# A change to a kernel

A Trainium2 kernel in raw Bass. Each change is traced through the code before it is run; then its result is given, and at the end why.

## The inputs

From the reference program:

~~~python
kernel_name = 'mk_xattn_ffn_d1_seqx_r8_f8f17d'
~~~

The reference program's inputs, by name, type and shape:

~~~text
x: float32 [2, 256, 256]
ctx_512: float32 [2, 512, 64]
L0_xattn_Wq: float32 [2048, 256]
L0_xattn_w_kc_q: float32 [16, 128, 192]
L0_xattn_w_kc_kv: float32 [16, 128, 64]
L0_xattn_W_qr: float32 [16, 192, 64]
L0_xattn_W_kr: float32 [16, 64, 64]
L0_xattn_Wo: float32 [256, 2048]
L0_ffn_gate_weight: float32 [32, 256]
L0_ffn_e_score_correction_bias: float32 [32]
L0_ffn_w1: float32 [32, 128, 256]
L0_ffn_w3: float32 [32, 128, 256]
L0_ffn_w2: float32 [32, 256, 128]
L0_ffn_ws1: float32 [128, 256]
L0_ffn_ws3: float32 [128, 256]
L0_ffn_ws2: float32 [256, 128]
~~~

## The kernel

This version passes the check below. Parts that the changes do not touch are left out, as marked.

~~~python
from contextlib import ExitStack
import numpy as np
import concourse.bass as bass
from concourse import mybir
ALU = mybir.AluOpType
ACT = mybir.ActivationFunctionType
AX = mybir.AxisListType
F32 = mybir.dt.float32
F32R = mybir.dt.float32r
U32 = mybir.dt.uint32
BF16 = mybir.dt.bfloat16
P = 128
B, S, D = 2, 256, 256
L, DC = 512, 64
H, K, R, CQ = 16, 128, 64, 192
T = B * S
TT = T // P
ND = D // P
LC = L // P
HALF = CQ // 2
E, G, GE, TOPG, TOPK, I = 32, 4, 8, 2, 4, 128
SCALE = 2.5
EPS = 1e-5
HG = 4
NG = H // HG
NPG = HG // 2
NP = H // 2
NQT = 3
TAIL = 2 * HALF - P
REST = HALF - TAIL
WM = HG * (D + CQ)
WG = NPG * NQT * P + NPG * P
WN = HG * (DC + D)
WGRP = WM + WG + WN
TILES = H * B * (S // P)
TPG = TILES // NG
WE = 2 * ND * I + D
# ... lines 38 to 51 left out
GRPS = TILES // 4
QR, PR = 3, 4
LOOK, ALAG, CLAG = 2, 5, 7
PACE = 3
BY_V = (1, 3)
def build(nc, x, ctx_kv, w_attn, w_gate, gate_bias, w_exp, rope_q, rope_x, rope_kv, ident_in, iota_in, w_sh, moe_c, iota_t, xn_dram, y_dram, out):
    with ExitStack() as stack:
        def sb(name, shape, dt=F32):
            return stack.enter_context(nc.sbuf_tensor(name, shape, dt))
        def sem(name):
            return stack.enter_context(nc.semaphore(name))
        x_sb = sb("x_sb", [P, TT, D])
        xn = sb("xn", [P, TT, D])
        xnT = sb("xnT", [P, 2, ND, T], F32R)
        nmat = sb("nmat", [P, NP, D])
# ... lines 67 to 72 left out
        ctT = sb("ctT", [P, NP, T])
# ... lines 74 to 76 left out
        ident = sb("ident", [P, P])
        iota = sb("iota", [P, E])
        gateT = sb("gateT", [P, ND, E])
# ... lines 80 to 84 left out
        nmax = sb("nmax", [P, TILES])
        psum_e = sb("psum_e", [P, TILES])
        rsum = sb("rsum", [P, TILES])
# ... lines 88 to 95 left out
        masked = sb("masked", [P, TT, E])
# ... lines 97 to 113 left out
        eo = sb("eo", [P, E], U32)
        place = sb("place", [P, NK], U32)
        placef = sb("placef", [P, 3, NK])
        wsum = sb("wsum", [P, TT, 3])
        wslot = sb("wslot", [P, DIR])
        tokf = sb("tokf", [P, DIR])
        shift = sb("shift", [P, TT, 1])
        empty = sb("empty", [BLK, 2 * NU])
        epsc = sb("epsc", [P, 1])
        warm = sb("warm", [P, 2])
        early = ExitStack()
        def sb_early(name, shape, dt=F32):
            return early.enter_context(nc.sbuf_tensor(name, shape, dt))
        wring = sb_early("wring", [P, 2 * WGRP])
        msplit = sb_early("msplit", [P, SPL_M * 2 * WE], F32R)
        abuf = sb_early("abuf", [P, 2, 2 * NQT, T])
        roped = sb_early("roped", [P, NPG, NQT, T])
        qsp = sb_early("qsp", [P, QR, 2, T], F32R)
        gmat = sb_early("gmat", [P, NPG, NQT, P])
        early.close()
        wall = sb("wall", [P, E * WE])
        bank = [stack.enter_context(nc.psum_tensor(f"bank{i}", [P, 512], F32)) for i in range(8)]
        shared = bank[0:2]
        s_ps = bank[2:5]
        t_ps = bank[5:7]
        pv_ps = bank[7]
        r_ps = bank[3:5]
# ... lines 141 to 147 stand in the diff
        rank_ps = bank[6][:, 0:TT * E]
        base_ps = bank[3][:, 0:E]
        incl_ps = bank[3][0:E, E:2 * E]
        eo_ps = bank[4][0:E, 0:E]
        cnt_ps = bank[7][0:E, 0:E]
        inv_ps = bank[7][0:BLK, 0:2 * NU]
        xt_ps = bank[3]
        hu_ps = bank[0:2]
        gt_ps = bank[6]
        acc_ps = (bank[4], bank[7])
        sw_ps = bank[7][0:BLK, D:D + 2 * DIR]
        yu_ps = (bank[2], bank[5])
        def half_of(g):
            return (g % 2) * WGRP
        def wq(g, i, dc):
            a = half_of(g) + i * (D + CQ) + dc * P
            return wring[:, a:a + P]
        def wkcq(g, i):
            a = half_of(g) + i * (D + CQ) + D
            return wring[:, a:a + CQ]
        def wqrT(g, j, k):
            a = half_of(g) + WM + (j * NQT + k) * P
            return wring[:, a:a + P]
        def wkrT(g, j):
            a = half_of(g) + WM + NPG * NQT * P + j * P
            return wring[:, a:a + P]
        def wkv(g, i):
            a = half_of(g) + WM + WG + i * DC
            return wring[:, a:a + DC]
        def woT(g, i):
            a = half_of(g) + WM + WG + HG * DC + i * D
            return wring[:, a:a + D]
        m_v = msplit[:, 0:2 * ND * NPG * NQT * P].rearrange("p (s d j k n) -> p s d j k n", s=2, d=ND, j=NPG, k=NQT)
        moe = kvtab[:, :, :, :].rearrange("p n a c -> p (n a c)")
        rt_flat = rtmp[:, :, :].rearrange("p a t -> p (a t)")
# ... lines 183 to 189 stand in the diff
        ones = xnT[:, :, :, :].rearrange("p a d t -> p (a d t)")
        one_both = ones[:, 0:2 * T].rearrange("p (s i e) -> p s i e", s=2, e=E)
        hot_both = ct_flat[:, 4 * T:6 * T].rearrange("p (s i e) -> p s i e", s=2, e=E)
        one_r = ones[:, 2 * T:4 * T].rearrange("p (i r) -> p i r", r=BLK)
        sel_b = ct_flat[:, 3 * T:4 * T]
        eleft = eq_v[:, 0:TT * E].rearrange("p (t e) -> p t e", t=TT)
        xg = rope[:, :, :, :].rearrange("p k a s -> p (k a) s")
        xTu = nmat[:, 0:XS, :].rearrange("p r (d q) -> p r d q", d=ND)
        yu = nmat[:, XS:XS + YS, :]
        kv_flat = kv[:, :, :].rearrange("p n c -> p (n c)")
        su = kv_flat[:, 0:2 * I].rearrange("p (r n) -> p r n", r=2)
        gu = kv_flat[:, 2 * I:4 * I].rearrange("p (r n) -> p r n", r=2)
        gTu = ctmp[:, :, :].rearrange("p a s -> p (a s)")[:, 0:GS * P].rearrange("p (r n) -> p r n", r=GS)
        one_hot = kdup[:, :, :].rearrange("p a t -> p (a t)").rearrange("p (r i t) -> p r i t", r=2, i=2)
        yd = xnT[:, :, :, :].rearrange("p a d t -> p (a d t)").rearrange("p (r i a d) -> p r i a d", r=2, i=2, a=2)
        tokens = rt_flat[:, 2 * T:3 * T]
        w_both = ct_flat[:, 6 * T:6 * T + 2 * NK * DIR].rearrange("p (s i e) -> p s i e", s=2, e=DIR)
        y4 = ctT[:, :, :].rearrange("p n t -> p (n t)").rearrange("p (t k d) -> p t k d", t=TT, k=TOPK)
        iota_both = moe[:, C_OV:C_EX].rearrange("p (s e) -> p s e", s=2)
        iota_ex, diag_e = moe[:, C_EX:C_DG], moe[0:E, C_DG:C_END]
        lower, ones_e, iota_b = moe[:, C_LT:C_ONE], moe[:, C_ONE:C_IOTA], moe[:, C_IOTA:C_PAD]
        pad_row, val_row = moe[:, C_PAD:C_VAL], moe[:, C_VAL:C_TS]
        tri_s, tri_i = moe[0:E, C_TS:C_TI], moe[0:E, C_TI:C_OV]
        rope_turn = pT[:, PR - 1, 0:2, :]
        probs = [prob[:, 0, :], prob[:, 1, :], prob[:, 2, :], xn[:, 0:2, :].rearrange("p t d -> p (t d)")]
        wide = xn[:, 2:4, :].rearrange("p t (s m) -> p t s m", s=2)
        def f(ap):
            return ap.bitcast(F32)
        d_x = sem("d_x"); d_kv = sem("d_kv"); d_const = sem("d_const"); d_rope = sem("d_rope"); d_turn = sem("d_turn"); d_gate = sem("d_gate")
        d_wm = [[sem(f"d_wm{i}_{j}") for j in range(HG)] for i in range(2)]
        d_wg = [sem(f"d_wg{i}") for i in range(2)]
        d_wn = [sem(f"d_wn{i}") for i in range(2)]
        d_ws = sem("d_ws")
        d_sh = sem("d_sh"); d_moe = sem("d_moe"); d_xn = [sem(f"d_xn{i}") for i in range(TT)]
        d_xg = [sem(f"d_xg{i}") for i in range(XG)]; d_yu = [sem(f"d_yu{i}") for i in range(YS // 2)]
        d_y4 = [sem(f"d_y4{i}") for i in range(TT * TOPK)]
        d_out = sem("d_out")
        chain_v = sem("chain_v")
        chain_p = sem("chain_p")
        ln_std = sem("ln_std"); ln_mv = sem("ln_mv"); ln_xn = sem("ln_xn")
        kv_roped = sem("kv_roped")
        xT_mm = sem("xT_mm"); xT_hi = sem("xT_hi"); xT_lo = sem("xT_lo")
        kT_mm = sem("kT_mm"); kT_hi = sem("kT_hi"); kT_lo = sem("kT_lo")
        wk_full = sem("wk_full"); wk_out = sem("wk_out"); m_lo = sem("m_lo")
        rope_a = sem("rope_a"); rope_p = sem("rope_p")
        q_lo = sem("q_lo")
        s_mm = sem("s_mm"); s_max = sem("s_max"); s_exp = sem("s_exp"); s_inv = sem("s_inv")
        t_mm = sem("t_mm"); t_out = sem("t_out"); t_outv = sem("t_outv")
        r_mm = sem("r_mm"); s_wide = sem("s_wide"); pv_mm = sem("pv_mm"); c_half = sem("c_half"); c_sum = sem("c_sum")
# ... lines 239 to 245 stand in the diff
        base_mm = sem("base_mm"); cmp_done = sem("cmp_done"); eo_mm = sem("eo_mm"); eo_done = sem("eo_done")
        one_done = sem("one_done"); r_done = sem("r_done")
        inv_mm = sem("inv_mm"); idx_done = sem("idx_done")
        placed = sem("placed")
        xt_mm = sem("xt_mm"); xt_ev = sem("xt_ev"); hu_mm = sem("hu_mm"); su_done = sem("su_done"); gu_done = sem("gu_done")
        gt_mm = sem("gt_mm"); gt_ev = sem("gt_ev"); yu_mm = sem("yu_mm"); yu_ev = sem("yu_ev")
        fill_in = sem("fill_in"); q_own = sem("q_own"); q_swap = sem("q_swap"); q_hi = sem("q_hi")
        d_iota = sem("d_iota"); w_one = sem("w_one"); sw_mm = sem("sw_mm"); sw_done = sem("sw_done")
        acc_end = sem("acc_end"); oh_done = sem("oh_done"); yd_hi = sem("yd_hi"); acc_mm = sem("acc_mm")
        fin = sem("fin")
        PLAN = [
            {0: "-G1", 1: "-C1 -z1", 2: "M0", 3: "M1", 4: "-P0 -P1 -P2 A0", 6: "B0", 7: "C0 G0", 8: "M2 M3", 9: "A1 G1", 10: "B1 R0 R1 R2", 11: "C1", 13: "N0", 15: "P0 P1 P2"},
            {0: "-N1", 3: "M0 M1", 6: "A0 B0 M2", 7: "G0 M3 C0", 9: "z0 A1 B1", 10: "R0 R1 R2", 11: "C1", 12: "G1", 14: "P0 P1", 15: "P2 N0"},
            {1: "-N1", 2: "M0", 3: "M1", 6: "A0 B0", 7: "M2 C0", 8: "G0 M3", 10: "A1 B1", 11: "R0 R1 R2 C1", 13: "N0", 14: "G1", 15: "N1"},
            {0: "-P0 -P1 -P2", 2: "O0 O1 O2 O3", 8: "O4", 11: "S0", 15: "O5 O6"},
        ]
        def steps(t):
            g = t // TPG
            for s in PLAN[g].get(t % TPG, "").split():
                yield (g, s[1], int(s[2])) if s[0] == "-" else (g + 1, s[0], int(s[1]))
        PROLOGUE = [(0, s[0], int(s[1])) for s in "W6 M0 M1 W1 X0 M2 E0 W1 A0 x0 B0 C0 z0 M3 G0 K0 N0 R0 N1 R1 R2 A1 B1".split()]
        SEQ = PROLOGUE + [s for t in range(TILES) for s in steps(t)]
        USED = [s for s in SEQ if s[1] in "MGABCN" or (s[1] in "RP" and s[2] == NQT - 1)]
        USE = {s: u for u, s in enumerate(USED)}
        BY_DVE = [(NPG * g + i, "xyz".index(kind)) for g, kind, i in SEQ if kind in "xyz"]
        BY_POOL = [(p, k) for p in range(NP) for k in range(NQT) if (p, k) not in BY_DVE]
        AHEAD = ((0, "A", 0), (0, "C", 0), (0, "C", 1))
        ALONE = (0, "B", 0)
        TURNED = [s for s in USED if s[1] in "ABC" and s not in AHEAD and s != ALONE]
        OWN_BANK = {(0, "M", 2): 2, (0, "M", 3): 3, (0, "C", 0): 4, (0, "B", 1): 5}
        SHARED = [s for s in USED if s not in OWN_BANK]
        def work(u):
            s = USED[u]
            return bank[OWN_BANK[s]] if s in OWN_BANK else shared[SHARED.index(s) % 2]
        def out_count(u):
            return len([s for s in USED[:u + 1] if s not in AHEAD])
        def use(g, kind, i):
            return USE[g, kind, i]
        N_DONE = [max(use(g, kind, i) for kind, i in (("N", 1), ("M", HG - 1), ("G", 1))) + 1 for g in range(NG)]
        Q_DONE = [[max(use(g, kind, j) for kind in "ABC") + 1 for j in range(NPG)] for g in range(NG)]
        def await_out(eng, t):
            n, r = divmod(t, 4)
            k = len([i for i in range(r + 1) if i in BY_V])
            if r + 1 > k or n:
                eng.wait_ge(t_out, (4 - len(BY_V)) * n + r + 1 - k)
            if k or (n and BY_V):
                eng.wait_ge(t_outv, len(BY_V) * n + k)
        def m_parts(u, i):
            src = work(u)[:, 0:ND * CQ].rearrange("p (d a n) -> p d a n", d=ND, a=2)
# ... lines 295 to 321 left out
        def _(sp):
            sp.dma_start(x_sb[:, :, :], x).then_inc(d_x, 16)
            def load_group(g, part):
                if part[0] == "m":
                    a, n, s = int(part[1]) * (D + CQ), D + CQ, d_wm[g % 2][int(part[1])]
# ... lines 327 to 330 left out
            sp.dma_start(ident[:, :], ident_in).then_inc(d_const, 16)
# ... lines 332 to 341 left out
            sp.dma_start(gateT[:, :, :], w_gate).then_inc(d_gate, 16)
# ... lines 343 to 346 left out
            for g in range(2, NG):
# ... lines 348 to 353 left out
            for n, end in enumerate((WGRP, 2 * WGRP, 2 * WGRP + SPL_M * 2 * WE, 2 * WGRP + SPL_M * 2 * WE + 4 * NQT * T)):
                if n == 0:
                    sp.wait_ge(wk_full, N_DONE[NG - 2])
                elif n == 1:
                    sp.wait_ge(wk_full, N_DONE[NG - 1])
                elif n == 2:
                    sp.wait_ge(wk_full, max(*Q_DONE[NG - 1], N_DONE[NG - 1]))
# ... lines 361 to 365 left out
            sp.wait_ge(q_lo, NP)
# ... lines 367 to 370 left out
            sp.wait_ge(s_mm, TILES)
# ... lines 372 to 388 left out
        def _(pe):
# ... lines 390 to 396 left out
            def first_turned(u):
                m_hi, m_low = m_v[:, 0, :, 0, 0, :], m_v[:, 1, :, 0, 0, :]
                pe.wait_ge(wk_out, out_count(use(0, "M", 1)))
                for dc in range(ND):
                    pe.wait_ge(xT_hi, dc + 1)
                    pe.matmul(work(u)[:, :], m_hi[:, dc, :], xnT[:, 0, dc, :], start=(dc == 0), stop=False)
                pe.wait_ge(m_lo, 2)
                for dc in range(ND):
                    pe.matmul(work(u)[:, :], m_low[:, dc, :], xnT[:, 0, dc, :], start=False, stop=False)
                for dc in range(ND):
                    pe.wait_ge(xT_lo, dc + 1)
                    mm = pe.matmul(work(u)[:, :], m_hi[:, dc, :], xnT[:, 1, dc, :], start=False, stop=(dc == ND - 1))
                mm.then_inc(wk_full, 1)
            def bank_free(u):
                n = SHARED.index(USED[u]) if USED[u] in SHARED else 0
                if USED[u] == (0, "B", 1):
                    pe.wait_ge(kT_lo, 2)
                if n >= 2:
# ... lines 415 to 421 left out
                    else:
                        pe.wait_ge(wk_out, out_count(use(g, kind, i)))
                        if kind in "ABC" and (g, kind, i) != ALONE:
                            pe.wait_ge(q_swap, TURNED.index((g, kind, i)) + 1)
            def step(g, kind, i):
# ... lines 427 to 429 left out
                if kind == "M":
                    pe.wait_ge(d_wm[g % 2][i], 16 * (g // 2 + 1))
                    for dc in range(ND):
                        mm = pe.matmul(work(u)[:, dc * CQ:(dc + 1) * CQ], wq(g, i, dc), wkcq(g, i),
# ... lines 434 to 440 left out
                elif kind == "N":
                    pe.wait_ge(d_wn[g % 2], 16 * (g // 2 + 1))
                    for k in range(2):
                        mm = pe.matmul(work(u)[k * DC:(k + 1) * DC, 0:D], wkv(g, 2 * i + k), woT(g, 2 * i + k),
                                       start=True, stop=True)
                    mm.then_inc(wk_full, 1)
                elif kind in "ABC":
# ... lines 448 to 452 left out
                    for dc in range(ND):
                        mm = split3(work(u)[:, :], m_v[:, 0, dc, i, k, :], m_v[:, 1, dc, i, k, :],
                                    xnT[:, 0, dc, :], xnT[:, 1, dc, :], dc == 0, dc == ND - 1)
                    mm.then_inc(wk_full, 1)
                elif kind in "RP":
                    j = "RP".index(kind)
                    u = use(g, kind, 2)
                    if i == 0:
                        bank_free(u)
                        pe.wait_ge(wk_out, out_count(use(g, "G", j)))
                    await_roped(pe, NPG * g + j, i)
                    if i < 2:
                        pe.matmul(work(u)[i * R:(i + 1) * R, :], gmat[:, j, i, i * R:(i + 1) * R], roped[:, j, i, :],
                                  start=True, stop=False, skip_group_check=True)
                    else:
                        pe.matmul(work(u)[:, :], gmat[:, j, i, :], roped[:, j, i, :],
                                  start=False, stop=True, skip_group_check=True).then_inc(wk_full, 1)
                elif kind == "W":
                    fill(i)
                elif kind == "X":
                    pe.wait_ge(d_const, 16)
                    for tt in range(TT):
                        pe.wait_ge(ln_xn, tt + 1)
                        for dc in range(ND):
                            mm = pe.transpose(t_ps[dc][:, tt * P:(tt + 1) * P], xn[:, tt, dc * P:(dc + 1) * P], ident[:, :])
                    mm.then_inc(xT_mm, 1)
                elif kind == "K":
                    pe.wait_ge(kv_roped, 1)
                    for n in range(B * LC):
                        mm = pe.transpose(t_ps[n // LC][:, (n % LC) * P:(n % LC + 1) * P],
                                          kvr[:, n, :, :].rearrange("p a c -> p (a c)"), ident[:, :])
                    mm.then_inc(kT_mm, 1)
                elif kind == "O":
                    pe.wait_ge(wk_out, out_count(len(USED) - 1))
# ... lines 487 to 497 stand in the diff
                                  start=False, stop=False, skip_group_check=True)
            def scores(t):
                n, hh, st = t // 4, (t // 2) % 2, t % 2
                p, b = divmod(n, 2)
                pe.wait_ge(q_lo, p + 1)
                if t == 0:
                    pe.wait_ge(kT_lo, 2)
                    pe.wait_ge(m_lo, HG)
                if t >= 3:
                    pe.wait_ge(s_exp, t - 2)
                q = qsp[:, p % QR, hh, b * S + st * P:b * S + (st + 1) * P]
                pe.matmul(s_ps[t % 3][:, :], q, kdup[:, 0, b * L:(b + 1) * L], start=True, stop=False)
                pe.matmul(s_ps[t % 3][:, :], q, kdup[:, 1, b * L:(b + 1) * L], start=False, stop=True) \
                  .then_inc(s_mm, 1)
            def transposes(t):
                pe.wait_ge(s_exp, t + 1)
                if t == 0:
                    pe.wait_ge(wk_out, out_count(use(0, "B", 1)))
                    pe.wait_ge(q_swap, TURNED.index((0, "B", 1)) + 1)
                if t >= 2:
                    await_out(pe, t - 2)
                for lc in range(LC):
                    mm = pe.transpose(t_ps[t % 2][:, lc * P:(lc + 1) * P], probs[t % 4][:, lc * P:(lc + 1) * P],
                                      ident[:, :])
                mm.then_inc(t_mm, 1)
            def quotients(n):
                pe.wait_ge(s_wide, n + 1)
                for st in range(2):
                    mm = pe.transpose(pv_ps[:, S + st * P:S + (st + 1) * P], wide[:, n % 2, st, :], ident[:, :])
                mm.then_inc(r_mm, 1)
            def attend(n):
                b = n % 2
                await_out(pe, 4 * n + 3)
                if n >= 1:
                    pe.wait_ge(c_sum, n)
                for lc in range(LC):
                    for hh in range(2):
                        mm = pe.matmul(pv_ps[hh * DC:(hh + 1) * DC, 0:S], kvr[:, b * LC + lc, 0, :],
                                       pT[:, (2 * n + hh) % PR, lc, :], start=(lc == 0), stop=(lc == LC - 1))
                        if lc == LC - 1:
                            mm.then_inc(pv_mm, 1)
            pe.wait_ge(fill_in, 1)
            for s in PROLOGUE:
                step(*s)
            pe.wait_ge(kT_lo, 2)
            for t in range(LOOK):
                scores(t)
            for t in range(TILES):
                if t % 2 == 0:
                    for u in range(t + LOOK, min(t + LOOK + 2, TILES)):
                        if u == LOOK + 1:
                            for s in steps(0):
                                step(*s)
                        scores(u)
                n, late = divmod(t - ALAG, 4)
                if late == 0 and n >= 0:
                    attend(n)
                if late == 1 and n >= 0:
                    quotients(n)
                if t >= 1:
                    for s in steps(t):
                        step(*s)
                if t % 2 == 0:
# ... lines 561 to 575 stand in the diff
                        mm = pe.transpose(bank_of[k][:, (dc * 2 + tt % 2) * P:(dc * 2 + tt % 2 + 1) * P],
                                          rows[:, tt, dc * P:(dc + 1) * P], ident[:, :])
                mm.then_inc(signal, 1)
# ... lines 579 to 590 stand in the diff
                    mm = pe.matmul(sw_ps, f(one_r[:, k, :]), w_both[:, :, k, :], start=(k == 0), stop=(k == NK - 1))
                mm.then_inc(sw_mm, 1)
            def combine(p):
                pe.wait_ge(yu_ev, NG_U // 2 + p + 1)
                pe.wait_ge(oh_done, p + 1)
                for i in range(2):
                    for hl in range(2):
                        for tt in range(TT):
                            mm = pe.matmul(acc_ps[tt // 2][:, (tt % 2) * D:(tt % 2 + 1) * D],
                                           one_hot[:, p % 2, i, tt * P:(tt + 1) * P], yd[:, p % 2, i, hl, :],
                                           start=(p == 0 and i == 0 and hl == 0 and tt % 2 == 0), stop=False, skip_group_check=True)
                mm.then_inc(acc_mm, 1)
            def combine_last(p):
                pe.wait_ge(yu_ev, NG_U // 2 + p + 1)
                pe.wait_ge(oh_done, p + 1)
                for tt in range(TT):
                    for i in range(2):
                        for hl in range(2):
                            mm = pe.matmul(acc_ps[tt // 2][:, (tt % 2) * D:(tt % 2 + 1) * D],
                                           one_hot[:, p % 2, i, tt * P:(tt + 1) * P], yd[:, p % 2, i, hl, :],
                                           start=False, stop=(i == 1 and hl == 1 and tt % 2 == 1), skip_group_check=True)
                    if tt % 2 == 1:
                        mm.then_inc(acc_end, 1)
            def x_rows(j):
                if j >= 1:
                    pe.wait_ge(xt_ev, j)
                for u in (2 * j, 2 * j + 1):
                    pe.wait_ge(d_xg[u % XG], 16 * (u // XG + 1))
                    for dc in range(ND):
                        mm = pe.transpose(xt_ps[:, (u % 2 * ND + dc) * P:(u % 2 * ND + dc + 1) * P],
                                          xg[:, u % XG, dc * P:(dc + 1) * P], ident[:, :])
                mm.then_inc(xt_mm, 1)
            def hidden(j):
# ... lines 624 to 626 left out
                for u in (2 * j, 2 * j + 1):
                    for dc in range(ND):
                        for s, w in enumerate((over_w[u], u * WE)):
                            mm = pe.matmul(hu_ps[j % 2][s * BLK:(s + 1) * BLK, (u % 2) * 2 * I:(u % 2 + 1) * 2 * I],
                                           xTu[:, u % XS, dc, s * BLK:(s + 1) * BLK],
                                           wall[:, bass.ds(w + dc * 2 * I, 2 * I)], start=(dc == 0), stop=(dc == ND - 1))
                mm.then_inc(hu_mm, 1)
            def g_rows(j):
# ... lines 635 to 637 left out
                for i in range(2):
                    mm = pe.transpose(gt_ps[:, i * P:(i + 1) * P], gu[:, i, :], ident[:, :])
                mm.then_inc(gt_mm, 1)
            def out_rows(j):
                pe.wait_ge(gt_ev, j + 1)
                if j == 0:
                    pe.wait_ge(sh_sum, TT)
                if j >= 2:
                    pe.wait_ge(yu_ev, j - 1)
                for u in (2 * j, 2 * j + 1):
                    for s, w in enumerate((over_w[u], u * WE)):
                        mm = pe.matmul(yu_ps[j % 2][s * BLK:(s + 1) * BLK, (u % 2) * D:(u % 2 + 1) * D],
                                       gTu[:, u % GS, s * BLK:(s + 1) * BLK],
                                       wall[:, bass.ds(w + 2 * ND * I, D)], start=True, stop=True)
                mm.then_inc(yu_mm, 1)
            def shared_hidden(w, signal):
                for dc in range(ND):
                    a = dc * 2 * I + w * I
                    mm = pe.matmul(sh_ps[w][:, :], w_shared[:, a:a + I], xT_f[:, dc, :], start=(dc == 0), stop=(dc == ND - 1))
                mm.then_inc(signal, 1)
            def shared_out(k):
                for tt in range(2 * k, 2 * k + 2):
                    mm = pe.matmul(sy_ps[k][:, (tt % 2) * D:(tt % 2 + 1) * D], sh_g[:, tt * P:(tt + 1) * P],
                                   w_shared[:, 2 * ND * I:2 * ND * I + D], start=True, stop=True)
                mm.then_inc(sh_mm, 1)
            for k in range(TT // 2):
                pe.wait_ge(x1_done, k + 1)
                rows_T(k, r_ps, x_sb, y_mm)
# ... lines 666 to 674 stand in the diff
                rows_T(k, n_ps, xn, n_mm)
            keep_busy(4)
            pe.wait_ge(n_ev, TT // 2)
            pe.wait_ge(d_sh, 16)
            shared_hidden(0, sh1_mm)
            pe.wait_ge(const_b, 1)
            pe.wait_ge(em_done, 1)
            for tt in range(TT):
                mm = pe.matmul(cnt_ps, emask[:, tt, :], ones_b[:, 0:E], start=(tt == 0), stop=(tt == TT - 1))
            mm.then_inc(cnt_mm, 1)
            for tt in range(TT - 1):
                pe.matmul(rank_ps[:, (tt + 1) * E:], ones_b[:, :],
                          emask[:, tt, :].unsqueeze(1).to_broadcast([P, TT - 1 - tt, E]),
                          start=(tt == 0), stop=False, skip_group_check=True)
            mm = pe.matmul(rank_ps, lower_b[:, :], emask[:, :, :].rearrange("p t e -> p (t e)"), start=False, stop=True,
                           skip_group_check=True)
            mm.then_inc(rank_mm, 1)
            pe.matmul(base_ps, ones_e[0:E, 0:1].to_broadcast([E, P]), diag_e, start=True, stop=False, skip_group_check=True)
            pe.wait_ge(ov_done, 1)
            pe.matmul(base_ps, over[0:E, 2, 0:1].to_broadcast([E, P]), tri_s, start=False, stop=True, skip_group_check=True) \
              .then_inc(base_mm, 1)
            pe.matmul(incl_ps, tri_i, over[0:E, 2, :], start=True, stop=True).then_inc(base_mm, 1)
            pe.wait_ge(cmp_done, 1)
            pe.matmul(eo_ps, ones_e[0:E, :], found[0:E, :], start=True, stop=True).then_inc(eo_mm, 1)
            shared_hidden(1, sh3_mm)
            pe.wait_ge(eo_done, 1)
# ... lines 701 to 738 left out
        def _(act):
            act.wait_ge(ln_mv, TT)
            act.activation(std[:, 0:TT, 0], mv[:, 0:TT, 1], ACT.Sqrt, bias=epsc[:, :]).then_inc(ln_std, 1)
            def step(g, kind, i):
# ... lines 743 to 747 left out
                if kind == "M":
# ... lines 749 to 753 left out
                    act.copy(parts[-1][0], parts[-1][2]).then_inc(wk_out, 1)
                elif kind == "G":
                    if g >= 1:
                        act.wait_ge(wk_full, use(g - 1, "RP"[i], 2) + 1)
                    act.copy(gmat[:, i, :, :].rearrange("p k n -> p (k n)"), work(u)[:, 0:NQT * P]).then_inc(wk_out, 1)
                elif kind == "N":
                    act.copy(nmat[:, NPG * g + i, :], work(u)[:, 0:D]).then_inc(wk_out, 1)
                elif kind in "ABC":
# ... lines 762 to 769 left out
                    act.copy(abuf[0:TAIL, i, NQT + k, :], work(u)[TAIL:P, :]).then_inc(wk_out, 1)
                elif kind in "RP" and i == NQT - 1:
# ... lines 772 to 777 left out
                    act.copy(qsp[R:P, p % QR, 1, :], work(u)[R:P, :]).then_inc(wk_out, 1)
                elif kind == "E":
                    act.activation(warm[:, 0:1], epsc[:, :], ACT.Exp)
                elif kind == "X":
                    act.wait_ge(xT_mm, 1)
                    for dc in range(ND):
                        act.copy(xnT[:, 0, dc, :], t_ps[dc][:, :]).then_inc(xT_hi, 1)
# ... lines 785 to 801 left out
            def quotient_rows(n):
                act.wait_ge(r_mm, n + 1)
                if n >= 2:
                    act.wait_ge(c_sum, n - 1)
                act.copy(ctmp[:, n % 2, :], pv_ps[:, S:2 * S]).then_inc(c_half, 1)
            for s in PROLOGUE:
                step(*s)
            for t in range(LOOK):
                exps(t)
            for t in range(TILES):
                if t % 2 == 0:
                    for u in range(t + LOOK, min(t + LOOK + 2, TILES)):
# ... lines 814 to 817 left out
                for s in steps(t):
                    step(*s)
# ... lines 820 to 823 left out
            for n in range((TILES - 1 - CLAG) // 4 + 1, GRPS):
                quotient_rows(n)
            act.activation(warm[:, 1:2], epsc[:, :], ACT.Sqrt)
            for k in range(TT // 2):
                act.wait_ge(o_mm, k + 1)
                act.copy(x_sb[:, 2 * k:2 * k + 2, :].rearrange("p t d -> p (t d)"), o_ps[k][:, :]).then_inc(x1_done, 1)
            for k in range(TT // 2):
                act.wait_ge(y_mm, k + 1)
                act.copy(xraw_T[:, :, k * 2 * P:(k + 1) * 2 * P], r_ps[k][:, :].rearrange("p (d q) -> p d q", d=ND)).then_inc(y_fa, 1)
# ... lines 833 to 839 left out
            act.activation(sc[:, :, :], sfc[:, :, :], ACT.Sigmoid).then_inc(lg_sc, 1)
# ... lines 841 to 843 left out
            for k in range(TT // 2):
                act.wait_ge(n_mm, k + 1)
                act.copy(xT_f[:, :, k * 2 * P:(k + 1) * 2 * P], n_ps[k][:, :].rearrange("p (d q) -> p d q", d=ND)).then_inc(n_ev, 1)
# ... lines 847 to 872 left out
            def weighted_high(p):
# ... lines 874 to 878 left out
                for i in range(2):
                    last = act.activation(yd[:, p % 2, i, 0, :], yu_ps[j % 2][:, i * D:(i + 1) * D], ACT.Copy,
# ... lines 881 to 892 left out
        def _(dve):
# ... lines 894 to 927 left out
            def step(g, kind, i):
                if kind == "M":
                    u = use(g, kind, i)
                    dve.wait_ge(wk_out, out_count(u))
                    for n, (hi, lo, src) in enumerate(m_parts(u, i)):
                        last = dve.tensor_tensor(lo, src, f(hi), ALU.subtract)
                    last.then_inc(m_lo, 1)
                elif kind in "ABC" and (g, kind, i) not in AHEAD and (g, kind, i) != ALONE:
                    k, n = "ABC".index(kind), TURNED.index((g, kind, i))
                    dve.wait_ge(q_own, n + 1)
                    if g >= 1:
                        await_roped(dve, NPG * (g - 1) + i, k)
                    dve.tensor_copy(abuf[TAIL:P, i, NQT + k, :], work(use(g, kind, i))[0:TAIL, :]).then_inc(q_swap, 1)
                elif kind in "xyz" and (g, "ABC"["xyz".index(kind)], i) in AHEAD:
                    k = "xyz".index(kind)
                    u = use(g, "ABC"[k], i)
                    dve.wait_ge(d_turn, 16)
                    dve.wait_ge(wk_full, u + 1)
                    rope_banked(u, i, k).then_inc(rope_a, 1)
                    await_roped(dve, NPG * g + i, k)
                elif kind in "xyz":
                    k = "xyz".index(kind)
                    dve.wait_ge(d_rope, 16)
                    dve.wait_ge(wk_out, out_count(use(g, "ABC"[k], i)))
                    dve.wait_ge(q_swap, TURNED.index((g, "ABC"[k], i)) + 1)
                    rope_tile(dve, link, g, i, k, 0).then_inc(rope_a, 1)
                    await_roped(dve, NPG * g + i, k)
                elif kind in "RP" and i == NQT - 1:
                    p = NPG * g + "RP".index(kind)
                    u = use(g, kind, i)
                    dve.wait_ge(q_hi, p + 1)
                    dve.tensor_tensor(qsp[R:P, p % QR, 0, :], work(u)[0:R, :], f(qsp[0:R, p % QR, 0, :]), ALU.subtract)
                    dve.wait_ge(wk_out, out_count(u))
                    dve.tensor_tensor(qsp[0:R, p % QR, 1, :], work(u)[R:P, :], f(qsp[R:P, p % QR, 1, :]), ALU.subtract) \
                       .then_inc(q_lo, 1)
                elif kind == "X":
                    for dc in range(ND):
                        dve.wait_ge(xT_hi, dc + 1)
                        dve.tensor_tensor(xnT[:, 1, dc, :], t_ps[dc][:, :], f(xnT[:, 0, dc, :]), ALU.subtract) \
                           .then_inc(xT_lo, 1)
                elif kind == "K":
                    for n in range(2):
                        dve.wait_ge(kT_hi, n + 1)
                        dve.tensor_tensor(kdup[:, 1, n * L:(n + 1) * L], t_ps[n][:, :], f(kdup[:, 0, n * L:(n + 1) * L]),
                                          ALU.subtract).then_inc(kT_lo, 1)
# ... lines 973 to 991 left out
            def ctx(n):
                p, b = divmod(n, 2)
                dve.wait_ge(pv_mm, 2 * n + 2)
                dve.wait_ge(c_half, n + 1)
                dve.tensor_tensor(ctT[:, p, b * S:(b + 1) * S], pv_ps[:, 0:S], ctmp[:, n % 2, :], ALU.mult).then_inc(c_sum, 1)
            for s in PROLOGUE:
                step(*s)
            for t in range(LOOK):
                row_max(t)
            for t in range(TILES):
                if t % 2 == 0:
                    for u in range(t + LOOK, min(t + LOOK + 2, TILES)):
                        row_max(u)
                else:
                    for u in (t - 1, t):
                        if u % 4 in BY_V:
                            prob_out(u)
                if t >= 4 and t % 4 == 0:
                    inverse(t // 4 - 1)
                n, late = divmod(t - CLAG, 4)
                if late == 0 and n >= 0:
                    ctx(n)
                for s in steps(t):
                    step(*s)
            inverse(GRPS - 1)
            for n in range((TILES - 1 - CLAG) // 4 + 1, GRPS):
                ctx(n)
            dve.wait_ge(gs_mm, 1)
            dve.scalar_tensor_tensor(gateT[:, :, :], gsum_ps.unsqueeze(1).to_broadcast([P, ND, E]), -1.0 / D, gateT[:, :, :],
                                     ALU.mult, ALU.add).then_inc(gate_c, 1)
            for tt in range(TT):
                if tt % 2 == 0:
                    dve.wait_ge(x1_done, tt // 2 + 1)
                dve.bn_stats(stat[:, TT + tt, :], x_sb[:, tt, :]).then_inc(x1_stat, 1)
            for tt in range(TT):
                dve.wait_ge(x1_stat, tt + 1)
                dve.bn_aggr(mv[:, TT + tt, :], stat[:, TT + tt, :]).then_inc(x2_mv, 1)
            dve.wait_ge(x2_std, 1)
# ... lines 1030 to 1038 stand in the diff
                dve.wait_ge(lg_sc, 1)
                link(dve.tensor_tensor(sfc[:, :, :], sc[:, :, :], bias[:, :].unsqueeze(1).to_broadcast([P, TT, E]), ALU.add))
                for tt in range(TT):
                    for g in range(G):
                        last = dve.max(g8[:, tt, g, :], sfc[:, tt, g * GE:(g + 1) * GE])
                link(last)
                link(dve.tensor_tensor(gs[:, :, 0:G], g8[:, :, :, 0], g8[:, :, :, 1], ALU.add))
                for tt in range(TT):
                    last = dve.max(gtop[:, tt, :], gs[:, tt, :])
                link(last)
                link(dve.tensor_copy(gkill[:, :, 0:TOPG], gtop[:, :, 0:TOPG]))
                for tt in range(TT):
                    last = dve.match_replace(gleft[:, tt, :], gkill[:, tt, :], gs[:, tt, :], GONE)
                link(last)
                link(dve.tensor_tensor(gmask[:, :, :], gs[:, :, 0:G], gleft[:, :, 0:G], ALU.not_equal))
                link(dve.tensor_tensor(masked[:, :, :].rearrange("p t (g e) -> p (t g) e", g=G),
                                       sfc[:, :, :].rearrange("p t (g e) -> p (t g) e", g=G),
                                       gmask[:, :, :].rearrange("p t g -> p (t g)").unsqueeze(2)
                                       .to_broadcast([P, TT * G, GE]), ALU.mult))
                link(dve.tensor_scalar(masked[:, :, :], masked[:, :, :], 0.0, None, ALU.add))
                for tt in range(TT):
                    last = dve.max(etop[:, tt, :], masked[:, tt, :])
                link(last)
                link(dve.tensor_copy(ekill[:, :, 0:TOPK], etop[:, :, 0:TOPK]))
                for tt in range(TT):
                    last = dve.match_replace(eleft[:, tt, :], ekill[:, tt, :], masked[:, tt, :], GONE)
                link(last)
                dve.tensor_tensor(emask[:, :, :], masked[:, :, :], eleft, ALU.not_equal).then_inc(em_done, 1)
# ... lines 1067 to 1138 left out
            def weighted_rows(p):
# ... lines 1140 to 1144 left out
                for i in range(2):
                    last = dve.scalar_tensor_tensor(yd[:, p % 2, i, 1, :], yu_ps[j % 2][:, i * D:(i + 1) * D], wslot[:, 2 * p + i:2 * p + i + 1],
# ... lines 1147 to 1184 left out
            def shared_sum(k):
                dve.wait_ge(sh_mm, k + 1)
                for tt in range(2 * k, 2 * k + 2):
                    dve.tensor_tensor(x_sb[:, tt, :], sy_ps[k][:, (tt % 2) * D:(tt % 2 + 1) * D], x_sb[:, tt, :], ALU.add) \
# ... lines 1189 to 1204 left out
            def add_sum(tt):
                dve.wait_ge(acc_end, tt // 2 + 1)
                return dve.tensor_tensor(x_sb[:, tt, :], acc_ps[tt // 2][:, (tt % 2) * D:(tt % 2 + 1) * D], x_sb[:, tt, :], ALU.add)
# ... lines 1208 to 1217 left out
        def _(pool):
# ... lines 1219 to 1232 left out
            def ropes(g, j):
                p = NPG * g + j
                for k in range(NQT):
                    if (p, k) in BY_DVE:
                        continue
                    pool.wait_ge(wk_out, out_count(use(g, "ABC"[k], j)))
# ... lines 1239 to 1243 left out
            for g in range(NG):
# ... lines 1245 to 1284 left out
def kernel(x, ctx_512, L0_xattn_Wq, L0_xattn_w_kc_q, L0_xattn_w_kc_kv, L0_xattn_W_qr, L0_xattn_W_kr, L0_xattn_Wo,
# ... lines 1286 to 1292 left out
    x_l = c(a(x).reshape(TT, P, D).transpose(1, 0, 2))
    kv_l = c(a(ctx_512).reshape(B * LC, P, DC).transpose(1, 0, 2))
    w_attn = np.zeros((NG, P, WGRP), f32)
    wq = a(L0_xattn_Wq).reshape(NG, HG, K, D)
    wkcq = a(L0_xattn_w_kc_q).reshape(NG, HG, K, CQ)
    w_attn[:, :, 0:WM] = np.concatenate([wq, wkcq], axis=3).transpose(0, 2, 1, 3).reshape(NG, K, WM)
    wqr, wkr = a(L0_xattn_W_qr), a(L0_xattn_W_kr)
    rows = tile_rows()
    for g in range(NG):
# ... lines 1302 to 1312 left out
    w_attn[:, :, o:o + HG * DC] = a(L0_xattn_w_kc_kv).reshape(NG, HG, K, DC).transpose(0, 2, 1, 3).reshape(NG, K, HG * DC)
    w_attn[:, :, o + HG * DC:] = a(L0_xattn_Wo).T.reshape(NG, HG, K, D).transpose(0, 2, 1, 3).reshape(NG, K, HG * D)
    gate_l = c(a(L0_ffn_gate_weight).T.reshape(ND, P, E).transpose(1, 0, 2))
    bias_l = c(np.broadcast_to(a(L0_ffn_e_score_correction_bias), (P, E)))
    def expert(w1, w3, w2):
        up = np.stack([w.transpose(0, 2, 1).reshape(-1, ND, P, I) for w in (w1, w3)], 3)
        return np.concatenate([up.transpose(0, 2, 1, 3, 4).reshape(-1, P, 2 * ND * I), w2.transpose(0, 2, 1)], axis=2)
# ... lines 1320 to 1331 left out
    ident = np.eye(P, dtype=f32)
# ... lines 1333 to 1348 left out
    arrays = {"x": x_l, "ctx_kv": kv_l, "w_attn": w_attn, "w_gate": gate_l, "gate_bias": bias_l, "w_exp": c(w_exp),
              "rope_q": rope_q, "rope_x": rope_x, "rope_kv": rope_kv, "ident": ident, "iota": iota, "w_sh": c(w_sh), "moe_c": moe_c,
# ... lines 1351 to 1353 left out
    xn_dram = nc.dram_tensor("xn_rows", (T, D), F32, kind="Internal").ap()
    y_dram = nc.dram_tensor("y_rows", (NG_U * P, D), F32, kind="Internal").ap()
    out = nc.dram_tensor("out_rows", (T, D), F32, kind="ExternalOutput").ap()
    build(nc, *aps, xn_dram, y_dram, out)
    r = run_bass_kernel_spmd(nc, [{f"in_{n}": v for n, v in arrays.items()}], core_ids=[0])
    return r.results[0]["out_rows"].reshape(B, S, D)
~~~

## The check

Each version is built for the chip and then run in the instruction-level simulator with its race detector on. The run must end, and the outputs must be finite and agree with the reference within bounds. A version can fail by a data race, a semaphore race, a deadlock, NaN or inf, wrong values, a read of memory that it has not written, or a refusal by the build. The simulator fills memory that was never written with NaN and refuses most reads of bytes that still belong to an earlier tile. The race detector takes semaphore waits and drains, with what follows from them, as order. Queue order serves between TensorE's matmuls and transposes, except in the row-tile case below; on another engine it does not order a compute instruction's write after an earlier compute instruction's read, whatever the distance. It also counts as data races, when nothing orders them, two engines on one PSUM bank and 32-partition quadrant, reads included; two matmuls from different row tiles of one tiling mode into one bank and quadrant; and two Pool instructions in which different Q7 cores both read or both write the same 16 partitions, the cores being counted from each operand's start partition. A wait on an engine's compute instruction covers its earlier compute instructions. Most reads of SBUF or PSUM bytes last written under another tensor's name are refused, padding included.

## Change 1, to the kernel above

~~~diff
--- before.py
+++ after.py
@@ -141,7 +141,6 @@
         n_ps = (bank[2], bank[5])
         gsum_ps = bank[2][:, 0:E]
         o_ps = bank[0:2]
-        lgT_ps = bank[7][:, 0:P]
         g_ps = bank[6][:, 0:P]
         sh_ps = bank[0:2]
         sy_ps = (bank[2], bank[5])
@@ -183,7 +182,6 @@
         w_shared = rt_flat[:, 0:WE]
         xT_f = kvr[:, :, :, :].rearrange("p n a c -> p (n a c)").rearrange("p (d t) -> p d t", d=ND)
         xraw_T = pT[:, :, :, :].rearrange("p r c s -> p (r c s)")[:, 0:ND * T].rearrange("p (d t) -> p d t", d=ND)
-        lgT = masked[:, :, :].rearrange("p t e -> p (t e)")
         eq_v = prob[:, 0, :]
         sh_s, sh_g = prob[:, 1, :], prob[:, 2, :]
         ct_flat = ctT[:, :, :].rearrange("p n t -> p (n t)")
@@ -239,7 +237,7 @@
         o_mm = sem("o_mm"); x1_done = sem("x1_done"); x1_stat = sem("x1_stat"); x2_std = sem("x2_std"); x2_mv = sem("x2_mv"); x2_n = sem("x2_n")
         y_mm = sem("y_mm"); y_fa = sem("y_fa"); n_mm = sem("n_mm"); n_ev = sem("n_ev"); rs_done = sem("rs_done"); lg_n = sem("lg_n")
         gs_mm = sem("gs_mm"); gate_c = sem("gate_c")
-        lgT_mm = sem("lgT_mm"); lgT_ev = sem("lgT_ev"); lg_mm = sem("lg_mm"); lg_sc = sem("lg_sc")
+        lg_mm = sem("lg_mm"); lg_sc = sem("lg_sc")
         sh1_mm = sem("sh1_mm"); sh3_mm = sem("sh3_mm"); sh_silu = sem("sh_silu"); sh_gated = sem("sh_gated")
         sh_mm = sem("sh_mm"); sh_sum = sem("sh_sum")
         em_done = sem("em_done"); const_b = sem("const_b"); hot_done = sem("hot_done"); cnt_mm = sem("cnt_mm"); rank_mm = sem("rank_mm"); ov_done = sem("ov_done")
@@ -487,11 +485,8 @@
                     pe.wait_ge(q_lo, NP)
                     pe.wait_ge(c_sum, 2 * i + 2)
                     for tt in range(TT):
-                        mm = pe.matmul(o_ps[tt // 2][:, (tt % 2) * D:(tt % 2 + 1) * D], ctT[:, i, tt * P:(tt + 1) * P],
-                                       nmat[:, i, :], start=(i == 0 and tt % 2 == 0), stop=(i == NP - 1 and tt % 2 == 1),
-                                       skip_group_check=True)
-                        if i == NP - 1 and tt % 2 == 1:
-                            mm.then_inc(o_mm, 1)
+                        pe.matmul(o_ps[tt // 2][:, (tt % 2) * D:(tt % 2 + 1) * D], ctT[:, i, tt * P:(tt + 1) * P],
+                                       nmat[:, i, :], start=(i == 0 and tt % 2 == 0), stop=False, skip_group_check=True)
                 elif kind == "S":
                     for tt in range(TT):
                         pe.matmul(o_ps[tt // 2][:, (tt % 2) * D:(tt % 2 + 1) * D], ident[:, :], x_sb[:, tt, :],
@@ -561,15 +556,24 @@
                     transposes(t)
                     transposes(t + 1)
             for n in range((TILES - 2 - ALAG) // 4 + 1, GRPS):
-                if n > (TILES - 1 - ALAG) // 4:
-                    attend(n)
+                pe.wait_ge(c_sum, n)
                 quotients(n)
+                attend(n)
+            def last_rows(k):
+                i = NP - 1
+                pe.wait_ge(wk_out, out_count(len(USED) - 1))
+                pe.wait_ge(c_sum, 2 * i + 1 + k)
+                for tt in range(2 * k, 2 * k + 2):
+                    mm = pe.matmul(o_ps[k][:, (tt % 2) * D:(tt % 2 + 1) * D], ctT[:, i, tt * P:(tt + 1) * P], nmat[:, i, :],
+                                   start=False, stop=(tt % 2 == 1), skip_group_check=True)
+                mm.then_inc(o_mm, 1)
+            last_rows(0)
             pe.wait_ge(d_gate, 48)
             pe.wait_ge(d_moe, 16)
             for dc in range(ND):
                 mm = pe.matmul(gsum_ps, ones_e[:, 0:1].to_broadcast([P, P]), gateT[:, dc, :], start=(dc == 0), stop=(dc == ND - 1))
             mm.then_inc(gs_mm, 1)
-            step(NG, "O", NP - 1)
+            last_rows(1)
             def rows_T(k, bank_of, rows, signal):
                 for tt in range(2 * k, 2 * k + 2):
                     for dc in range(ND):
@@ -579,12 +583,12 @@
             def keep_busy(n, into=0):
                 for _ in range(n):
                     pe.matmul(bank[into][:, :], kdup[:, 0, 0:P], kdup[:, 0, 0:L], start=True, stop=True)
-            def logits_T(k):
-                for dc in range(ND):
-                    for tt in range(2 * k, 2 * k + 2):
-                        mm = pe.matmul(lgT_ps[tt * E:(tt + 1) * E, :], gateT[:, dc, :], xraw_T[:, dc, tt * P:(tt + 1) * P],
+            def logits(k):
+                for tt in range(2 * k, 2 * k + 2):
+                    for dc in range(ND):
+                        mm = pe.matmul(g_ps[:, tt * E:(tt + 1) * E], xraw_T[:, dc, tt * P:(tt + 1) * P], gateT[:, dc, :],
                                        start=(dc == 0), stop=(dc == ND - 1))
-                mm.then_inc(lgT_mm, 1)
+                mm.then_inc(lg_mm, 1)
             def slot_weights():
                 pe.wait_ge(w_one, 1)
                 for k in range(NK):
@@ -666,9 +670,7 @@
             pe.wait_ge(gate_c, 1)
             for k in range(TT // 2):
                 pe.wait_ge(y_fa, k + 1)
-                logits_T(k)
-            pe.wait_ge(lgT_ev, 1)
-            pe.transpose(g_ps, lgT, ident[:, :]).then_inc(lg_mm, 1)
+                logits(k)
             keep_busy(6)
             for k in range(TT // 2):
                 pe.wait_ge(x2_n, 2 * k + 2)
@@ -1030,9 +1032,7 @@
             dve.reciprocal(rstd[:, TT:2 * TT, 0], std[:, TT:2 * TT, 0]).then_inc(rs_done, 1)
             dve.wait_ge(rs_done, 1)
             dve.scalar_tensor_tensor(shift[:, :, 0], mv[:, TT:2 * TT, 0], -1.0, rstd[:, TT:2 * TT, 0], ALU.mult, ALU.mult).then_inc(rs_done, 1)
-            dve.wait_ge(lgT_mm, TT // 2)
-            dve.tensor_copy(lgT, lgT_ps).then_inc(lgT_ev, 1)
-            dve.wait_ge(lg_mm, 1)
+            dve.wait_ge(lg_mm, TT // 2)
             dve.tensor_tensor(sfc[:, :, :], g_ps.rearrange("p (t e) -> p t e", t=TT), rstd[:, TT:2 * TT, :].to_broadcast([P, TT, E]),
                               ALU.mult).then_inc(lg_n, 1)
             def route():
~~~

### Trace

1. Hunks in order.
- H1, H2, H3: `lgT_ps` (bank[7][:, 0:128]), `lgT` (view of `masked`), and the semaphores `lgT_mm` and `lgT_ev` are removed.
- H4: step "O" loses its `stop` and its `o_mm` increment. It touches `o_ps` (banks 0 and 1).
- H5: the tail loop becomes `wait c_sum >= n`, `quotients(n)`, `attend(n)`, on bank 7, with `r_mm`, `pv_mm` and `c_half`. A new `last_rows(k)` replaces `step(NG, "O", 7)` and runs once on each side of the `gsum_ps` matmuls (bank 2).
- H6: `logits` writes `g_ps` (bank[6][:, 0:128]) directly and increments `lg_mm`.
- H7: TensorE's `lgT_ev` wait and its transpose are removed.
- H8: VectorE's copy into `lgT` is removed, and it now waits `lg_mm >= 2`.

2. Range of the tail loop. TILES = 16·2·2 = 64, GRPS = 16, ALAG = 5.
- In the main loop `attend(n)` fires at t = 4n+5 ≤ 63, so n runs up to 14 (t = 61). `quotients(n)` fires at t = 4n+6, also up to 14 (t = 62).
- The tail starts at (64−2−5)//4+1 = 57//4+1 = 15, so it covers n = 15 only.
- The old test `n > 58//4 = 14` was true for 15, so `attend(15)` ran once before and runs once now. `pv_mm` still ends at 32 and `r_mm` at 16.
- Only the order changes: it was attend then quotients, and it is now quotients then attend.

3. Is `quotients(15)` safe ahead of `attend(15)`? It transposes into `pv_ps[:, 256:512]`, on all four quadrants of bank 7.
- Earlier readers of the bank are ScalarE's `quotient_rows(14)` and VectorE's `ctx(14)`.
- The new `pe.wait_ge(c_sum, 15)` is met by the increment of `ctx(14)`. That instruction waited `c_half >= 15`, which is the copy in `quotient_rows(14)`. Both readers are therefore ordered before the transposes.
- `s_wide >= 16` is waited inside `quotients`. No printed producer on that path needs `pv_mm` from `attend(15)`: VectorE runs `inverse(GRPS - 1)` before its tail `ctx` calls.
- VectorE's tail starts at (63−7)//4+1 = 15, and `ctx(14)` runs at t = 63. It needs `pv_mm >= 30` and `c_half >= 15`, both from work TensorE issued in the main loop. No cycle arises through `c_sum >= 15`.

4. What follows `r_mm` reaching 16? In `quotients` the second transpose carries `mm.then_inc(r_mm, 1)`.
- ScalarE's `quotient_rows(15)` waits `r_mm >= 16` and `c_sum >= 14`, then runs `act.copy(ctmp[:, 1, :], pv_ps[:, S:2 * S])`. That is a read of bank 7, columns 256 to 511, on partitions 0 to 127.
- TensorE goes straight on to `attend(15)`. Its waits are `await_out(pe, 63)` and `c_sum >= 15`.
- It then issues 8 matmuls into `pv_ps[hh*64:(hh+1)*64, 0:256]`. hh = 0 covers quadrants 0 and 1, and hh = 1 covers quadrants 2 and 3, all in bank 7.

5. Does anything order those matmuls against the ScalarE copy?
- Matmuls before the copy would need ScalarE to wait on `pv_mm`, or for something after it on TensorE. `quotient_rows` waits only on `r_mm` and `c_sum`. In the passing order `r_mm = n+1` came from a transpose queued after `attend(n)`, so that wait covered the earlier matmuls. Now the transposes are queued first and cover nothing of `attend(15)`.
- The copy before the matmuls would need TensorE to wait for `c_half >= 16`, or for something after it. `c_sum >= 15` covers only `c_half >= 15`.
- `await_out(pe, 63)` gives n = 15, r = 3, k = 2, so the waits are `t_out >= 2·15+4−2 = 32` and `t_outv >= 32`. These are the probability evacuations of tiles 60 to 63.
- VectorE's `prob_out(63)` runs in the main loop at t = 63. ScalarE's evacuation of tile 62 is in the lines left out inside its main loop (820 to 823). `quotient_rows(15)` is printed after that loop, in the tail `range(15, 16)`.
- So `t_out = 32` is raised before ScalarE issues the copy and does not cover it.
- The columns are disjoint (0 to 255 against 256 to 511), but that does not help. The Trainium skill, "PSUM — Partial Sum Buffer", states that two engines on one bank and quadrant collide even at different addresses. The check counts such a pair as a data race. The TensorE write in `attend(15)` and the ScalarE read in `quotient_rows(15)` are unordered on bank 7.

6. Written-bits in bank 7. `attend` uses `start=(lc == 0)` per half, on separate quadrants, after the transposes. A start clears bits and leaves data, so the quotient columns keep their values. `ctx(15)` waits `pv_mm >= 32` and `c_half >= 16`, so its values would be right if the collision were absent.

7. `last_rows`, with i = 7.
- `ctx(n)` writes `ctT[:, p, b*256:(b+1)*256]` with p, b = divmod(n, 2). `ctx(14)` writes tokens 0 to 255 of p = 7 and raises `c_sum` to 15. `ctx(15)` writes tokens 256 to 511 and raises it to 16.
- k = 0 reads tt 0 and 1 (tokens 0 to 255) after `c_sum >= 15`. k = 1 reads tt 2 and 3 after `c_sum >= 16`. Both match their writers.
- `nmat[:, 7]` is covered by the `wk_out` wait. The dropped `q_lo >= NP` wait was already taken by O0 to O6 on the same engine.
- `start=False` continues the groups that O0 opened in banks 0 and 1. `o_mm` rises to 1, then 2, as before.
- ScalarE copies `o_ps[0]` (bank 0) while `last_rows(1)` writes bank 1 and `gsum_ps` writes bank 2. These are different banks, so the earlier release of `o_mm` is harmless here.
- ScalarE's write of `x_sb` follows `o_mm`, which covers the "S" matmuls that read it.

8. `logits`. The stationary operand is `xraw_T[:, dc, tile]`, 128×128 fp32, the moving operand is `gateT[:, dc, :]`, 128×32, and the output is 128 partitions by 32 columns. These are legal shapes.
- With dc inner, each tt group finishes before the next `start` clears bank 6's bits, so no open group loses its sum.
- The layout is (t e) with tokens on partitions, which is what `g_ps.rearrange("p (t e) -> p t e")` expects.
- The last readers of bank 6 as `t_ps[1]` are covered by `await_out(pe, 63)` earlier on TensorE. `y_fa` and `gate_c` guard the inputs.
- VectorE reads only after `lg_mm >= 2`, the second and last increment.

9. Waits that go with the removed block. `lgT_ev` put VectorE's `x2_std` and `rs_done` work before TensorE's later instructions.
- The next instruction, `keep_busy(6)`, writes bank 0. The last reader there is ScalarE's `o_ps[0]` copy, and TensorE waited `x1_done` for it.
- `rank_ps` in bank 6 follows `em_done`, which VectorE raises after its `g_ps` read through the `lg_n` and `lg_sc` chain.
- `masked` is written in `route` before it is read.

10. Weighing. The build should accept the change, semaphore totals are unchanged, and steps 7 to 9 close on printed waits. One fault stands: the swap in the tail loop leaves `attend(15)` on TensorE and `quotient_rows(15)` on ScalarE unordered on bank 7, on all quadrants. The missing order holds on every schedule and comes before any of the logits code. The forecast is a failure by a data race, in the form of a PSUM bank conflict.

Verdict before the run: it fails with a data race (chance of passing: 4 in 100).

### Result

The version failed with a data race.

~~~text
PsumBankConflict: PSUM bank conflict (core 0): Activation READ(bank7) and the earlier PE WRITE(bank7) both use PSUM bank 7, partitions 0-31, and nothing orders them: the earlier instruction is PE instruction #839 and engine Activation is only synchronized with PE instructions through #832.
Prior Instruction I-1587 :  PE Matmult out=[dt.float32@bank7_set:[[512, 64], [1, 256]]] in=[dt.float32@pT_set+2816:[[4096, 128], [1, 256]], dt.float32@kvr_set+896:[[1024, 128], [1, 64]]] start_tensor_calc=False stop_tensor_calc=True tile_size=(128, 64) tile_position=(0, 0)  update:S[pv_mm]++1
Current Instruction I-3388 : ACT TensorCopy wait:S[c_sum]>=14 out=[dt.float32@ctmp_set+256:[[512, 128], [1, 256]]] in=[dt.float32@bank7_set+256:[[512, 128], [1, 256]]]  update:S[c_half]++1
~~~

## Trying a fix

Step 5 found it: PE #839 is `attend(15)`'s last hh = 0 matmul, and I-3388 is `quotient_rows(15)`'s copy from bank 7, synchronized only through #832. TensorE must wait for `c_half` 16 between the swapped calls; this keeps the new order.

~~~diff
--- before.py
+++ after.py
@@ -559,4 +559,5 @@
                 pe.wait_ge(c_sum, n)
                 quotients(n)
+                pe.wait_ge(c_half, n + 1)
                 attend(n)
             def last_rows(k):
~~~

`c_half` reaches 16 only when the copy in `quotient_rows(15)` completes, so all eight matmuls follow that read. The copy needs `r_mm >= 16` and `c_sum >= 14`, neither from `attend(15)`, so no printed cycle arises. `ctx(15)` still waits for `pv_mm >= 32`. No count or space total changes. The remaining risk is a fault in the split rows or direct logits that this stop hid, though steps 7 to 9 hold. Chance of passing: 90 in 100.

The patched version passed the check.

The run confirms the forecast: no second fault showed, in the simulator only, since the patched version was not run on a chip. The patch cures the fault with a real order, and all of the change stays. It gives up only the overlap of `attend(15)` with the copy, which was the fault. The main loop needs no such wait: there `attend(n)` still precedes `quotients(n)`, and `attend(n + 1)` waits for `c_sum >= n + 1`, which follows the copy. That TensorE must wait, as said before the run, is too strict: a ScalarE wait for `pv_mm >= 32` before the copy would order the same pair the other way (inferred, not run).

## Why change 1 failed

The deciding rule is the check's: two engines on one PSUM bank and quadrant need an order even on disjoint columns. The Trainium skill, "PSUM — Partial Sum Buffer", agrees: on a chip such an overlap raises `PSUM_COLLISION` and the reader mostly gets wrong data (not run). Before the change the transposes were queued after `attend(n)`, so ScalarE's `r_mm` wait covered those matmuls too.

The trace in hindsight. The forecast before the run was right, and step 5 decided it. One clause of step 10 is false: semaphore totals are not all unchanged, since `lg_mm` ended at 1 before and ends at 2 now; VectorE's wait was raised to match, so the forecast does not hang on it. Step 5's claim that `t_out = 32` comes before the copy rested on ScalarE's left-out evacuation lines, and the message bears out that it does not cover the copy. Step 3 rested on the unprinted producer of `s_wide`. Step 8's cover of the last readers of bank 6 rested on `prob_out`, whose body is left out. The patched version keeps `logits` and `last_rows` unchanged, which supports steps 7 to 9 for the simulator only.

To carry over. When two TensorE blocks that write one PSUM bank are swapped, check whether another engine's wait on the formerly later block was also covering the formerly earlier one. If so, and the reader and the block that now comes second share a bank and quadrant, the two need another order, even on disjoint columns: the block waits for the reader's completion, or the reader waits for the block's.
